# Two-layer graph network with edge MLP and segment-softmax attention

A Trainium2 kernel in raw Bass, and a series of changes to it. Each change is traced through the code, then its result is given.

The printed part is mainly `attention`, which walks 135 chunks of 24 edge columns per partition (16 in the last two) as a first body, a loop of 14 rounds of three bodies, and two last bodies, with three buffers per stream. Sender rows reach `se[b]` by gathers that `gathered[b]` counts against `landed`, except for chosen columns. For a slot in `PATTERN`, the sync and scalar queues fetch 128 rows into `fetched[j]` and the scalar engine copies them into column 23. For a slot in `COPIED`, the vector engine collects columns of `R["sT"]` in `turned[j]`, the tensor engine transposes them into `turn_bank`, and the scalar engine copies that into `se[b]`. The semaphores `fetched_in[j]`, `placed`, `copied`, `copy_turned` and `copy_placed` order these steps, and the scalar engine places both kinds two chunks ahead of their use.

## The inputs

The reference program's inputs, by name, type and shape:

~~~text
x: float32 [12500, 64]
src: int32 [412500]
dst: int32 [412500]
edge_attr_64: float32 [412500, 64]
L0_gnn_W1: float32 [64, 64]
L0_gnn_b1: float32 [64]
L0_gnn_W2: float32 [64, 64]
L0_gnn_b2: float32 [64]
L0_gnn_G1: float32 [64, 64]
L0_gnn_g1: float32 [64]
L0_gnn_G2: float32 [64, 64]
L0_gnn_g2: float32 [64]
L1_gnn_Ws: float32 [64, 4, 16]
L1_gnn_bs: float32 [4, 16]
L1_gnn_Wr: float32 [64, 4, 16]
L1_gnn_br: float32 [4, 16]
L1_gnn_aw: float32 [16]
L1_gnn_ab: float32 [1]
~~~

## The kernel

This version passes the check below. Parts that the changes do not touch are left out, as marked.

~~~python
import concourse.bass as bass
from concourse import mybir
from contextlib import ExitStack
f32 = mybir.dt.float32
bf16 = mybir.dt.bfloat16
i32 = mybir.dt.int32
u8 = mybir.dt.uint8
ALU = mybir.AluOpType
ACT = mybir.ActivationFunctionType
AX = mybir.AxisListType.X
P = 128
N = 12500
F = 64
E = 412500
H = 4
HD = F // H
T = 4
CH = -(-E // (T * P))
RUN = CH * T
LAST = (E - (P - 1) * RUN) // T
E2 = E // 2
HB = 512
BLK = 2 * HB
J = BLK // P
NBLK = -(-E2 // BLK)
PAD_P = 86
PAD = (P * RUN - E) // PAD_P * F
NP, NJ = P, 98
NN = NP * NJ
JB = 7
JQ = (4, 3)
NS = NJ // JB
SR = 4
S1, S2, S3 = 75, 55, 100
Q = 3
NC = 102
ROW = F + 2 * H
HE = HD + 1
TA, B = 24, 3
CA = -(-RUN // TA)
TL = (RUN - (CA - 2) * TA) // 2
EARLY = 8
BEYOND = E2 + NBLK * BLK - P * RUN
GANG = 16
PATTERN = [(0, 0), (0, 2), (1, 0), (1, 2), (2, 0), (2, 2)]
NPICK = len(PATTERN)
ROUND = 3
LEAD = 3
SHARE = 5
SB = (CA // B - 3) // ROUND
PICKS = SB * NPICK + LEAD
COMING = [divmod(LEAD + k, NPICK) for k in range(NPICK)]
SP_ROWS = [(ahead, j, g) for ahead, j in COMING for g in range(SHARE)]
ACT_ROWS = [(ahead, j, g) for ahead, j in COMING for g in range(SHARE, P // GANG)]
SP_FIRST = [(0, j, g) for j in range(LEAD) for g in range(SHARE)]
ACT_FIRST = [(0, j, g) for j in range(LEAD) for g in range(SHARE, P // GANG)]
COPIED = [(0, 2), (2, 2)]
NCOPY = len(COPIED)
COPY_LEAD = 1
COPIES = SB * NCOPY + COPY_LEAD
COPY_ROWS = [(ahead, j, g) for ahead, j in [divmod(COPY_LEAD + k, NCOPY) for k in range(NCOPY)] for g in range(P // GANG)]
COPY_FIRST = [(0, j, g) for j in range(COPY_LEAD) for g in range(P // GANG)]
BIG = 1e30
EPS = 1e-5
HALF = 0.5 + 2.0 ** -24
def width(c):
    return TL if isinstance(c, int) and c >= CA - 2 else TA
def start(c):
    return (CA - 2) * TA + TL if isinstance(c, int) and c == CA - 1 else c * TA
def part(pieces, n, of):
    return pieces[len(pieces) * n // of:len(pieces) * (n + 1) // of]
def narrow(tile, w):
    return tile[:, :, :].rearrange("p a t -> p (a t)")[:, 0:tile.shape[1] * w].rearrange("p (a t) -> p a t", t=w)
class Body:
    def __init__(self, s, u):
        if u >= ROUND:
            s, u = s + 1, u - ROUND
        self.s, self.u, self.i = s, u, s * ROUND + (u + 1)
    def after(self, b):
        return (Body(self.s, self.u + 1), b - B) if b >= B else (self, b)
    def chunk(self, b):
        return self.i * B + b
    def picks(self, b):
        if isinstance(self.s, int) and (self.s < 0 or self.chunk(b) == CA - 1):
            return False
        return (self.u, b) in PATTERN
    def pick(self, b):
        return self.s * NPICK + PATTERN.index((self.u, b))
    def copies(self, b):
        if isinstance(self.s, int) and (self.s < 0 or self.chunk(b) >= CA - 2):
            return False
        return (self.u, b) in COPIED
    def copy(self, b):
        return self.s * NCOPY + COPIED.index((self.u, b))
    def others(self, b):
        return self.picks(b) + self.copies(b)
    def landed(self, b):
        if isinstance(self.s, int) and self.s < 0:
            return 16 * TA
        every = sum(at[1] == b for at in PATTERN + COPIED)
        here = sum(at[1] == b and at[0] <= self.u for at in PATTERN + COPIED)
        if isinstance(self.s, int) and self.chunk(b) >= CA - 2:
            here += TA - TL - ((self.u, b) in PATTERN) - ((self.u, b) in COPIED)
        return self.s * (16 * (TA * ROUND - every)) + 16 * (TA * (self.u + 2) - here)
FIRST, LAST_TWO = Body(-1, ROUND - 1), [Body(SB, 0), Body(SB, 1)]
def column_of(m):
    s, j = divmod(m, NPICK)
    u, b = PATTERN[j]
    return (Body(s, u).chunk(b) + 1) * TA - 1
def copied_column(j):
    return TA - 1 - (COPIED[j] in PATTERN)
def copied_edges(m):
    s, j = divmod(m, NCOPY)
# ... lines 114 to 120 left out
    def __init__(self, eng, sem, base=0):
        self.eng, self.sem, self.base, self.n = eng, sem, base, 0
# ... lines 123 to 126 left out
def edge_mlp(nc, R, A, D):
    with ExitStack() as ctx:
        def sb(name, shape, dt=f32):
            return ctx.enter_context(nc.sbuf_tensor(name, shape, dt))
        def ps(name, shape):
            return ctx.enter_context(nc.psum_tensor(name, shape, f32))
        def sem(name):
            return ctx.enter_context(nc.semaphore(name))
# ... lines 135 to 217 left out
        NI = (NBLK - 2) // 4
        NQ = NC // Q
        FIRST_WEIGHTS, WEIGHTS = 6, 6
# ... lines 221 to 224 left out
        TAIL = E2 - whole_rows
        def row(ap):
            return ap.rearrange("(a n) -> a n", a=1)
# ... lines 228 to 231 left out
        def _(sp):
            one = dict(allow_slow_non_contiguous=True)
            def load(c, b):
                sp.dma_start(edges[b][:, :].unsqueeze(1), edges_d[:, bass.ds(c, 1), :]).then_inc(loaded[b], 16)
            def load_keep(c, b):
                for s in range(2):
                    sp.dma_start(keepb[b][s * F:(s + 1) * F, :], keep_d[s][bass.ds(c, 1), :].to_broadcast([F, BLK])).then_inc(keep_in[b], 16)
            def store(c, b):
                for k in range(2):
# ... lines 241 to 310 left out
        def _(pe):
# ... lines 312 to 335 left out
            def turn_rows(c, m, k):
# ... lines 337 to 339 left out
                for j in range(4):
                    last = nc.tensor.transpose(tr_ps[:, k, j * P:(j + 1) * P], cols[:, 4 * k + j, :], R["ident"][:, :])
                last.then_inc(turned[k], 1)
            def step(c, m, round, first=False, last=False):
                for u in range(2):
# ... lines 345 to 365 left out
        def _(act):
# ... lines 367 to 379 left out
            def to_rows(c, b, pair):
                act.wait_ge(turned[1], c + 1)
                wait(act, stored[b], pair * 32)
                nc.scalar.activation(rows[b][:, :, J // 2:J, :].rearrange("p s j f -> p j s f"),
                                     tr_ps[:, 1, :].rearrange("p (j s f) -> p j s f", s=2, f=F), ACT.Copy).then_inc(rows_ready[1], 1)
            def step(c, m, pair, first=False, last=False):
                hid(c, 1)
# ... lines 387 to 414 left out
        def _(dve):
# ... lines 416 to 419 left out
            def scan(c, m, round, first=False):
# ... lines 421 to 423 left out
                for k in range(2):
                    wait(dve, turned[k], c - 3)
                carry = 0.0 if first else sums[(m + 3) % 4][:, BLK - 1:BLK]
                nc.vector.tensor_tensor_scan(sums[m][:, :], keepb[m][:, :], msg[m % 2][:, :], carry, ALU.mult, ALU.add).then_inc(scanned, 1)
            def to_rows(c, b, pair, first=False):
                dve.wait_ge(turned[0], c + 1)
                if not first:
                    dve.wait_ge(stored[b], pair * 32)
# ... lines 432 to 441 left out
            def find_first(q, n):
                dve.wait_ge(samples_in, 16)
                count(samples[:, :].unsqueeze(1).to_broadcast([P, Q, S1]), count1, q, S1, n)
                nc.vector.tensor_scalar(block1[:, :], count1[:, bass.ds(q * Q, Q)], -1.0, 0.0, ALU.add, ALU.max).then_inc(block1_known, 1)
            def find_second(q, n):
                dve.wait_ge(nodes2_in, q * (16 * Q) + 16 * Q)
                count(nodes2[:, :, :], count2, q, S2, n)
                wait(dve, block2_known, q)
                nc.vector.tensor_scalar(less[:, :], count2[:, bass.ds(q * Q, Q)], -1.0, 0.0, ALU.add, ALU.max).then_inc(less_ready, 1)
                dve.wait_ge(less_ready, q + 1)
                nc.vector.scalar_tensor_tensor(block2[:, :], block1[:, :], float(S2), less[:, :], ALU.mult, ALU.add).then_inc(block2_known, 1)
# ... lines 453 to 462 left out
            def body(i, n, first=False, second=False, third=False):
                early = isinstance(i, int) and i == 0
                for j in range(4):
                    step(i * 4 + (2 + j), (2 + j) % 4, i + j // 2, i * 2 + j // 2, second=early and j < 2)
                    search(i, j, first, second, third, n)
# ... lines 468 to 545 left out
        def _(pool):
            def fetch(q, rows, table, ids, known, sem):
                pool.wait_ge(known, q + 1)
                pool.sem_inc(turn, 1)
                for k in range(Q):
                    pool.indirect_dma_start(out=rows[:, k, :], out_offset=None, in_=table,
                                            in_offset=bass.IndirectOffsetOnAxis(ap=ids[:, k:k + 1], axis=0)).then_inc(sem, 16)
# ... lines 553 to 587 left out
def update_nodes(nc, R, A, D, gathered0):
    with ExitStack() as ctx:
        def sb(name, shape, dt=f32):
            return ctx.enter_context(nc.sbuf_tensor(name, shape, dt))
        def ps(name, shape):
            return ctx.enter_context(nc.psum_tensor(name, shape, f32))
        def sem(name):
            return ctx.enter_context(nc.semaphore(name))
# ... lines 596 to 641 left out
        def _(sp):
            sp.dma_start(R["bias"][:, :], A["L1_gnn_bs"].rearrange("h d -> (h d)").rearrange("(f a) -> f a", a=1)).then_inc(bias_in, 16)
            sp.wait_ge(padded, 1)
            src = A["src"][0:(P - 1) * RUN].rearrange("(p k) -> p k", k=RUN)
            sp.dma_start(R["src"][0:112, :], src[0:112, :]).then_inc(src_in, 16)
            sp.dma_start(R["src"][112:P - 1, :], src[112:P - 1, :]).then_inc(src_in, 16)
            sp.dma_start(R["src"][P - 1:P, 0:LAST * T], A["src"][(P - 1) * RUN:E].rearrange("(a k) -> a k", a=1)).then_inc(src_in, 16)
            sp.wait_ge(padded, 3)
            for tile, first in edges:
                for m, at in enumerate(first):
                    column = A["src"][at::RUN]
                    even = column.shape[0] // GANG
                    sp.dma_start(tile[0:even, m, :], column[0:even * GANG].rearrange("(g q) -> g q", q=GANG), allow_slow_non_contiguous=True)\
                        .then_inc(picks_in, 16)
                    if column.shape[0] < P:
                        sp.dma_start(tile[even:even + 1, m, 0:GANG - 1], column[even * GANG:P - 1].rearrange("(g q) -> g q", g=1),
                                     allow_slow_non_contiguous=True).then_inc(picks_in, 16)
            for k in range(NS):
                sp.wait_ge(sr_ready, k + 1)
                sp.dma_start(s_tab[:, k * JB:(k + 1) * JB, :], sr[k % SR][:, :, 0:F]).then_inc(tabled[k % SR], 16)
            sp.wait_ge(src_in, 48)
            sp.wait_ge(picks_in, 16 * sum(1 + (at + (P - 1) * RUN >= E) for _, first in edges for at in first))
            for b in range(SR):
                sp.wait_ge(tabled[b], 16 * len(range(b, NS, SR)))
        @block.gpsimd
        def _(pool):
            for j in range(NJ):
                pool.indirect_dma_start(out=agg[:, j, :], out_offset=None, in_=sums_d[0:P * RUN, :],
                                        in_offset=bass.IndirectOffsetOnAxis(ap=R["last"][:, j:j + 1], axis=0)).then_inc(agg_in[j // JB], 16)
            for k in range(NS):
                pool.wait_ge(sr_ready, k + 1)
                for m in range(JB):
                    j = k * JB + m
                    pool.indirect_dma_start(out=sums_d, out_offset=bass.IndirectOffsetOnAxis(ap=R["start"][:, j:j + 1], axis=0),
                                            in_=sr[k % SR][:, m, F:2 * F], in_offset=None).then_inc(scattered[k % SR], 16)
            for b in range(SR):
                pool.wait_ge(tabled[b], 16 * len(range(b, NS, SR)))
            for k in range(EARLY):
                pool.indirect_dma_start(out=R["se0"][:, k, :], out_offset=None, in_=D["s_proj"],
                                        in_offset=bass.IndirectOffsetOnAxis(ap=R["src"][:, k:k + 1], axis=0)).then_inc(gathered0, 16)
            for b in range(SR):
                pool.wait_ge(scattered[b], 16 * JB * len(range(b, NS, SR)))
        @block.tensor
        def _(pe):
            nc.tensor.matmul(half_ps[:, 0:F], R["half_state"][:, :], R["ident"][0:F, 0:F], start=True, stop=True).then_inc(half_in_ps, 1)
            for k in range(NS):
                pe.wait_ge(h_ready, k + 1)
                wait(pe, hT_ready, k * len(JQ))
                for j in range(JB):
                    last = nc.tensor.transpose(hT_ps[:, j // 4, (j % 4) * P:(j % 4 + 1) * P], hh[k % 2][:, j, :], R["ident"][:, :])
                last.then_inc(hT_in_ps, 1)
                pe.wait_ge(hT_ready, (k + 1) * len(JQ))
                wait(pe, sr_ready, k)
                for j in range(JB):
                    last = nc.tensor.matmul(pr_ps[:, j // 4, (j % 4) * P:(j % 4 + 1) * P], hT[:, j, :], R["wsr"][:, :], start=True, stop=True)
                last.then_inc(pr_in_ps, 1)
                wait(pe, t_ready, k * len(JQ))
                for q, w in enumerate(JQ):
                    last = nc.tensor.matmul(x_ps[0:F, q * 512:q * 512 + w * P], R["wsr"][:, 0:F],
                                            hT[:, 4 * q:4 * q + w, :].rearrange("f j n -> f (j n)"), start=True, stop=True)
                last.then_inc(t_in_ps, 1)
# ... lines 703 to 733 left out
        def _(dve):
# ... lines 735 to 763 left out
            nc.vector.memset(R["src"][96:P, LAST * T:RUN], 0).then_inc(padded, 1)
            nc.vector.memset(R["picks"][:, :, :], 0).then_inc(padded, 1)
            nc.vector.memset(R["copied"][:, :, :], 0).then_inc(padded, 1)
            pairs = [slice(2 * JB * k, 2 * JB * (k + 1)) for k in range(NS // 2)]
            spread = lambda x: x.unsqueeze(2).to_broadcast([P, 2 * JB, F])
# ... lines 769 to 794 left out
def attention(nc, R, A, D, gathered0, state_rows, states_in):
    with ExitStack() as ctx:
        def sb(name, shape, dt=f32):
            return ctx.enter_context(nc.sbuf_tensor(name, shape, dt))
        def ps(name, shape):
            return ctx.enter_context(nc.psum_tensor(name, shape, f32))
        def sem(name):
            return ctx.enter_context(nc.semaphore(name))
# ... lines 803 to 827 left out
        half = sb("half", [P, 1])
        fetched = [sb(f"fetched{j}", [P, F]) for j in range(NPICK)]
        turned = [sb(f"turned{j}", [F, P]) for j in range(NCOPY)]
        rows = state_rows
        den = [sb(f"den{b}", [P, H, TA]) for b in range(B)]
        held_ps, heads_bank, work_ps, turn_bank = ps("held_ps", [P, 3 * 512]), ps("heads_bank", [P, 512]), ps("work_ps", [P, 3 * 512]), ps("turn_bank", [P, 512])
        ex_bank, lg_bank = heads_bank[:, 0:H * TA], heads_bank[:, 256:256 + H * TA]
        def rneg(w):
            return held_ps[:, 0:F * w].rearrange("p (f t) -> p f t", t=w)
        def lg_ps(w):
            return lg_bank[:, 0:H * w].rearrange("p (h t) -> p h t", h=H)
        def num(w):
            return work_ps[:, 0:F * w].rearrange("p (h d t) -> p h d t", h=H, d=HD)
        def ex_ps(w):
            return ex_bank[:, 0:H * w].rearrange("p (h t) -> p h t", h=H)
        fetched_in = [sem(f"fetched_in{j}") for j in range(NPICK)]
        placed = sem("placed")
        copied = sem("copied")
        copy_turn = sem("copy_turn")
        copy_turned = sem("copy_turned")
        copy_placed = sem("copy_placed")
        heads_in = sem("heads_in")
        heads_out = sem("heads_out")
        prepared = sem("prepared")
        idx_ready = sem("idx_ready")
        turn = sem("turn")
        act_turn = sem("act_turn")
        pe_turn = sem("pe_turn")
        sp_turn = sem("sp_turn")
        gathered = [gathered0] + [sem(f"agathered{b}") for b in range(1, B)]
        rs_in = [sem(f"rs_in{b}") for b in range(B)]
        keepf_ready = sem("keepf_ready")
        kneg_ready = sem("kneg_ready")
        rnew_ready = sem("rnew_ready")
        carried = sem("carried")
        held = sem("held")
        rlast_ready = sem("rlast_ready")
        z_ready = sem("z_ready")
        mish_steps = sem("mish_steps")
        mish_ready = sem("mish_ready")
        scales_ready = sem("scales_ready")
        lg_ready = sem("lg_ready")
# ... lines 870 to 879 left out
        NI = CA // B
        rs_d = D["sums"][0:P * RUN, :].rearrange("(p k) f -> p (k f)", p=P)
        s_bytes = D["s_proj"].rearrange("n f -> (n f)").bitcast(u8).rearrange("(a n) -> a n", a=1)
        st_d = D["states"][0:P * RUN, :].rearrange("(p k) f -> p (k f)", p=P)
        @block.sync
        def _(sp):
            def load(c, b):
                w = width(c)
                sp.dma_start(rs[b][:, 0:w, :].rearrange("p k f -> p (k f)"), rs_d[:, bass.ds(start(c) * F, w * F)]).then_inc(rs_in[b], 16)
            def store(c, b):
                sp.wait_ge(rows_ready, (c + 1) * 3)
                w = width(c)
                sp.dma_start(st_d[:, bass.ds(start(c) * ROW, w * ROW)], rows[b][:, 0:w, :].rearrange("p k f -> p (k f)")).then_inc(stored[b], 16)
            def registers(name):
                return [sp.alloc_register(f"{name}_{q}") for q in range(GANG)]
            def fetch(s, pieces):
                for ahead, j, g in pieces:
                    m = (s + ahead) * NPICK + j
                    if g == 0 and not (isinstance(m, int) and m < NPICK):
                        sp.wait_ge(placed, m + 1)
                        sp.sem_inc(sp_turn, 1)
                    nodes = registers(f"row{'' if isinstance(s, int) else 's'}{ahead}_{j}_{g}")
                    sp.reg_load(nodes, R["picks"][g:g + 1, bass.ds(m, 1), :].rearrange("a i q -> a (i q)"))
                    for q in range(GANG):
                        at = sp.snap(nodes[q], donate=True, min_val=0, max_val=(NN - 1) * 4 * F)
                        sp.dma_start(fetched[j][g * GANG + q:g * GANG + q + 1, :].bitcast(u8), s_bytes[:, bass.ds(at, 4 * F)]).then_inc(fetched_in[j], 16)
            def body(at, last=False):
                first, whole = at is FIRST, at.s == SB if isinstance(at.s, int) else False
                for b in range(B):
                    c = at.chunk(b)
                    if not last:
                        sp.wait_ge(carried, c + 1)
                        load(c + B, b)
                    if not (first and b < 2):
                        store(c - 2, (b + 1) % B)
                    if first:
                        fetch(0, part(SP_FIRST, b, B))
                    elif not whole:
                        fetch(at.s, part(SP_ROWS, at.u * B + b, ROUND * B))
            sp.wait_ge(heads_in, 16)
            sp.dma_start(D["sums"][0:P * RUN, :].rearrange("(p k) f -> p k f", p=P)[:, 0:1, :], heads[:, :].unsqueeze(1)).then_inc(heads_out, 16)
            load(1, 1)
            load(2, 2)
            sp.wait_ge(heads_out, 16)
            load(0, 0)
            sp.wait_ge(prepared, 1)
            body(FIRST)
            with sp.Fori(0, SB) as s:
                for u in range(ROUND):
                    body(Body(s, u))
            body(LAST_TWO[0])
            body(LAST_TWO[1], last=True)
            store(CA - 2, (CA - 2) % B)
            store(CA - 1, (CA - 1) % B)
# ... lines 934 to 959 left out
        def _(pe):
# ... lines 961 to 981 left out
            def body(at, last=False):
                for b in range(B):
                    c = at.chunk(b)
                    pe.wait_ge(mish_ready, c + 1)
                    if not isinstance(c, int):
                        pe.sem_inc(pe_turn, 1)
                    if not (last and b + 1 >= B):
                        spread_keep(c + 1)
                    logits(c)
                    ahead, b2 = at.after(b + 2)
                    if not (last and b + 2 >= B) and ahead.copies(b2):
                        m, j = ahead.copy(b2), COPIED.index((ahead.u, b2))
                        pe.wait_ge(copied, m + 1)
                        pe.sem_inc(pe_turn, 1)
                        pe.wait_ge(copy_placed, m + 1)
                        pe.sem_inc(pe_turn, 1)
                        nc.tensor.transpose(turn_bank[:, 0:F], turned[j][:, :], R["ident"][0:F, 0:F]).then_inc(copy_turned, 1)
            pe.sem_inc(copy_turned, NCOPY)
            pe.wait_ge(prepared, 1)
            spread_keep(0)
            pe.wait_ge(scales_ready, HD)
            body(FIRST)
            with pe.Fori(0, SB) as s:
                for u in range(ROUND):
                    body(Body(s, u))
            body(LAST_TWO[0])
            body(LAST_TWO[1], last=True)
        @block.scalar
        def _(act):
            def kneg(c, b):
                w = width(c)
                keep_c = keep[:, bass.ds(start(c), w)]
                nc.scalar.activation(narrow(knegf[b], w), keep_c.unsqueeze(1).to_broadcast([P, H, w]), ACT.Copy, bias=-BIG, scale=BIG)\
                    .then_inc(kneg_ready, 1)
            def index(c, b):
                w = width(c)
                nc.scalar.activation(idx[b][:, 0:w], R["src"][:, bass.ds(start(c), w)], ACT.Copy).then_inc(idx_ready, 1)
            def tanh(c):
                w = width(c)
                act.wait_ge(z_ready, c + 1)
                nc.scalar.activation(narrow(t1, w), rneg(w), ACT.Tanh, scale=0.5).then_inc(mish_steps, 1)
            def soften(c):
                t = narrow(t1, width(c))
                act.wait_ge(mish_steps, c * 3 + 1)
                nc.scalar.activation(t, t, ACT.Ln, bias=half[:, :], scale=-0.5).then_inc(mish_steps, 1)
                act.wait_ge(mish_steps, c * 3 + 2)
                nc.scalar.activation(t, t, ACT.Tanh, scale=-1.0).then_inc(mish_steps, 1)
            def registers(name):
                return [act.alloc_register(f"{name}_{q}") for q in range(GANG)]
            def fetch(s, pieces):
                for ahead, j, g in pieces:
                    m = (s + ahead) * NPICK + j
                    if g == SHARE and not (isinstance(m, int) and m < NPICK):
                        act.wait_ge(placed, m + 1)
                        act.sem_inc(act_turn, 1)
                    rows_at = registers(f"own{'' if isinstance(s, int) else 's'}{ahead}_{j}_{g}")
                    act.reg_load(rows_at, R["picks"][g:g + 1, bass.ds(m, 1), :].rearrange("a i q -> a (i q)"))
                    for q in range(GANG):
                        at = act.snap(rows_at[q], donate=True, min_val=0, max_val=(NN - 1) * 4 * F)
                        act.dma_start(fetched[j][g * GANG + q:g * GANG + q + 1, :].bitcast(u8), s_bytes[:, bass.ds(at, 4 * F)]).then_inc(fetched_in[j], 16)
            def body(at, last=False):
                if at is FIRST:
                    lots = [part(ACT_FIRST, b, B) for b in range(B)]
                elif isinstance(at.s, int) and at.s == SB:
                    lots = [[] for b in range(B)]
                else:
                    lots = [part(ACT_ROWS, at.u * B + b, ROUND * B) for b in range(B)]
                ahead_s = 0 if at is FIRST else at.s
                for b in range(B):
                    c, first = at.chunk(b), at is FIRST
                    b2 = (b + 2) % B
                    w = width(c)
                    if not last:
                        act.wait_ge(gathered[b], at.landed(b))
                        index(c + B, b)
                    fetch(ahead_s, lots[b])
                    if not (last and b + 1 >= B):
                        tanh(c + 1)
                    act.wait_ge(exin_ready, c + 1)
                    nc.scalar.activation(ex_bank[:, 0:H * w], exin[:, 0:H * w], ACT.Exp).then_inc(ex_ready, 1)
                    nc.scalar.activation(dec[:, 0:H * w + H], decin[:, 0:H * w + H], ACT.Exp).then_inc(dec_ready, 1)
                    act.wait_ge(dec_ready, c + 1)
                    wait(act, rows_ready, c * 3)
                    nc.scalar.activation(num(w), dec[:, 0:H * w].rearrange("p (h t) -> p h t", h=H).unsqueeze(2).to_broadcast([P, H, HD, w]),
                                         ACT.Copy).then_inc(decf_ready, 1)
                    if not (last and b + 1 >= B):
                        soften(c + 1)
                    if not first:
                        act.wait_ge(stored[b], at.i * 16)
                    nc.scalar.activation(rows[b][:, 0:w, H * HE:ROW], narrow(mx[b], w).rearrange("p h t -> p t h"), ACT.Copy).then_inc(rows_ready, 1)
                    if not (last and b + 2 >= B):
                        kneg(c + 2, b2)
                    ahead, _ = at.after(b + 2)
                    if not (last and b + 2 >= B) and ahead.picks(b2):
                        j = PATTERN.index((ahead.u, b2))
                        wait(act, se_used, c)
                        act.wait_ge(fetched_in[j], ahead.s * (16 * P) + 16 * P)
                        nc.scalar.activation(se[b2][:, TA - 1, :], fetched[j][:, :], ACT.Copy).then_inc(placed, 1)
                    if not (last and b + 2 >= B) and ahead.copies(b2):
                        j = COPIED.index((ahead.u, b2))
                        wait(act, se_used, c)
                        act.wait_ge(copy_turned, ahead.copy(b2) + NCOPY + 1)
                        nc.scalar.activation(se[b2][:, copied_column(j), :], turn_bank[:, 0:F], ACT.Copy).then_inc(copy_placed, 1)
                    states = rows[b][:, 0:w, 0:H * HE].rearrange("p t (h e) -> p t h e", e=HE)
                    act.wait_ge(summed, c + 1)
                    nc.scalar.activation(states[:, :, :, 0:HD], num(w).rearrange("p h d t -> p t h d"), ACT.Copy).then_inc(rows_ready, 1)
                    nc.scalar.activation(states[:, :, :, HD], narrow(den[b], w).rearrange("p h t -> p t h"), ACT.Copy).then_inc(rows_ready, 1)
            act.sem_inc(placed, NPICK)
            act.sem_inc(copy_placed, 1)
            act.wait_ge(prepared, 1)
            kneg(0, 0)
            kneg(1, 1)
            tanh(0)
            soften(0)
            body(FIRST)
            with act.Fori(0, SB) as s:
                for u in range(ROUND):
                    body(Body(s, u))
            body(LAST_TWO[0])
            body(LAST_TWO[1], last=True)
        @block.vector
        def _(dve):
            flat = lambda x: x.rearrange("p f t -> p (f t)")
            STEP = 15
            def copy(s, pieces):
                for ahead, j, g in pieces:
                    m = (s + ahead) * NCOPY + j
                    if g == 0:
                        dve.wait_ge(copy_turned, m + 1)
                        dve.sem_inc(copy_turn, 1)
                    nodes = [dve.alloc_register(f"copy{'' if isinstance(s, int) else 's'}{ahead}_{j}_{g}_{q}") for q in range(GANG)]
                    dve.reg_load(nodes, R["copied"][g:g + 1, bass.ds(m, 1), :].rearrange("a i q -> a (i q)"))
                    for q in range(GANG):
                        at = dve.snap(nodes[q], donate=True, min_val=0, max_val=NN - 1)
                        last = nc.vector.tensor_copy(turned[j][:, g * GANG + q:g * GANG + q + 1], R["sT"][:, bass.ds(at, 1)])
                    if g == P // GANG - 1:
                        last.then_inc(copied, 1)
            def receivers(at, b, more=True):
                at, b = at.after(b)
                c = at.chunk(b)
                w = width(c)
                hold, new = rneg(w), narrow(rnew, w)
                dve.wait_ge(rs_in[b], at.i * 16 + 16)
                dve.wait_ge(keepf_ready, c + 1)
                nc.vector.scalar_tensor_tensor(new, hold, 1.0, rs[b][:, 0:w, :].rearrange("p k f -> p f k"),
                                               ALU.subtract, ALU.mult).then_inc(rnew_ready, 1)
                dve.wait_ge(rnew_ready, c + 1)
                wait(dve, rlast_ready, c)
                nc.vector.scalar_tensor_tensor(new[:, :, 0], rs[b][:, 0, :], km1[:, bass.ds(c, 1)], rlast[:, :], ALU.mult, ALU.add)\
                    .then_inc(carried, 1)
                dve.wait_ge(carried, c + 1)
                nc.vector.tensor_tensor_scan(held_ps[:, 0:F * w], held_ps[:, 0:F * w], flat(new), 0.0, ALU.mult, ALU.add)\
                    .then_inc(held, 1)
                dve.wait_ge(held, c + 1)
                if more:
                    nc.vector.tensor_scalar(rlast[:, :], hold[:, :, w - 1], keep0[:, bass.ds(c + 1, 1)], None, ALU.mult).then_inc(rlast_ready, 1)
            def add_senders(at, b, more=True):
                at, b = at.after(b)
                c = at.chunk(b)
                w = width(c)
                dve.wait_ge(gathered[b], at.landed(b))
                if at.picks(b):
                    dve.wait_ge(placed, at.pick(b) + (NPICK + 1))
                if at.copies(b):
                    dve.wait_ge(copy_placed, at.copy(b) + 2)
                if more:
                    dve.wait_ge(rlast_ready, c + 1)
                nc.vector.tensor_tensor(rneg(w), se[b][:, 0:w, :].rearrange("p k f -> p f k"), rneg(w), ALU.subtract).then_inc(z_ready, 1)
            def body(at, last=False):
                if at is FIRST:
                    copy_lots = [part(COPY_FIRST, b, B) for b in range(B)]
                elif isinstance(at.s, int) and at.s == SB:
                    copy_lots = [[] for b in range(B)]
                else:
                    copy_lots = [part(COPY_ROWS, at.u * B + b, ROUND * B) for b in range(B)]
                for b in range(B):
                    c, before = at.chunk(b), (b + 2) % B
                    w, ago = width(c), width(c - 1)
                    end = narrow(mx[before], ago)[:, :, ago - 1]
                    lgs, lgs_b, kneg, top = lg_ps(w), narrow(lgb, w), narrow(knegf[b], w), narrow(mx[b], w)
                    sums, dens = narrow(wse, w).rearrange("p (h d) t -> p h d t", h=H), narrow(dse, w)
                    steps, fade, exs, below = step[:, 0:H * w], decin[:, 0:H * w], ex_ps(w), narrow(den[b], w)
                    ending = last and b == B - 1
                    do = Order(dve, chain, c * STEP + PREP)
                    dve.wait_ge(mish_steps, c * 3 + 3)
                    nc.vector.tensor_tensor(narrow(mish, w), rneg(w), narrow(t1, w), ALU.mult).then_inc(mish_ready, 1)
                    if not ending:
                        dve.wait_ge(mish_ready, c + 1)
                        copy(0 if at is FIRST else at.s, copy_lots[b])
                        receivers(at, b + 1, more=not (last and b + 2 == B))
                        add_senders(at, b + 1, more=not (last and b + 2 == B))
                    dve.wait_ge(lg_ready, c + 1)
                    do(nc.vector.tensor_scalar(lgs_b, lgs, R["ab"][:, :], None, ALU.add))
                    do(nc.vector.scalar_tensor_tensor(lgs_b[:, :, 0], end, kn0[:, bass.ds(c, 1)], lgs_b[:, :, 0],
                                                      ALU.add, ALU.max))
                    dve.wait_ge(kneg_ready, c + 1)
                    if at is not FIRST:
                        dve.wait_ge(rows_ready, (c - B) * 3 + 3)
                    do(nc.vector.tensor_tensor_scan(flat(top), flat(kneg), flat(lgs_b), 0.0, ALU.add, ALU.max))
                    do(nc.vector.tensor_tensor(steps[:, 1:], flat(top)[:, 0:H * w - 1], flat(kneg)[:, 1:], ALU.add))
                    do(nc.vector.tensor_tensor(fade, steps, flat(top), ALU.subtract))
                    do(nc.vector.scalar_tensor_tensor(decin[:, H * w:H * w + H], end, kn0[:, bass.ds(c, 1)], top[:, :, 0],
                                                      ALU.add, ALU.subtract))
                    do(nc.vector.scalar_tensor_tensor(exin[:, 0:H * w], flat(lgs), R["ab"][:, :], flat(top), ALU.add, ALU.subtract))
                    dve.sem_inc(exin_ready, 1)
                    dve.wait_ge(ex_ready, c + 1)
                    do(nc.vector.tensor_copy(dens, exs))
                    nc.vector.tensor_tensor(sums, se[b][:, 0:w, :].rearrange("p k (h d) -> p h d k", h=H),
                                            exs.unsqueeze(2).to_broadcast([P, H, HD, w]), ALU.mult).then_inc(se_used, 1)
                    dve.wait_ge(dec_ready, c + 1)
                    do(nc.vector.tensor_tensor(tmp[:, :, :], nlast[:, :, :], dec[:, H * w:H * w + H].unsqueeze(2).to_broadcast([P, H, HE]), ALU.mult))
                    do(nc.vector.tensor_tensor(dens[:, :, 0], dens[:, :, 0], tmp[:, :, HD], ALU.add))
                    dve.wait_ge(se_used, c + 1)
                    do(nc.vector.tensor_tensor(sums[:, :, :, 0], sums[:, :, :, 0], tmp[:, :, 0:HD], ALU.add))
                    do(nc.vector.tensor_tensor_scan(flat(below), dec[:, 0:H * w], flat(dens), 0.0, ALU.mult, ALU.add))
                    do(nc.vector.tensor_copy(nlast[:, :, HD], below[:, :, w - 1]))
                    dve.wait_ge(decf_ready, c + 1)
                    do(nc.vector.tensor_tensor_scan(work_ps[:, 0:F * w], work_ps[:, 0:F * w], flat(narrow(wse, w)), 0.0, ALU.mult, ALU.add))
                    do(nc.vector.tensor_copy(nlast[:, :, 0:HD], num(w)[:, :, :, w - 1]))
                    dve.sem_inc(summed, 1)
                    assert do.n == STEP, do.n
            do = Order(dve, chain)
            do(nc.vector.tensor_scalar(R["picks"][:, :, :], R["picks"][:, :, :], 4 * F, None, ALU.mult))
            do(nc.vector.tensor_copy(ident16[:, :], R["ident"][:, :]))
            do(nc.vector.memset(half[:, :], HALF))
# ... lines 1207 to 1216 left out
            do(nc.vector.memset(step[:, 0:1], -BIG))
            dve.sem_inc(prepared, 1)
            PREP = do.n
            for d in range(HD):
                nc.vector.tensor_scalar(scaled[:, d, :], R["ident"][:, :], R["aw"][:, d:d + 1], None, ALU.mult).then_inc(scales_ready, 1)
            receivers(FIRST, 0)
            add_senders(FIRST, 0)
            body(FIRST)
            with dve.Fori(0, SB) as s:
                for u in range(ROUND):
# ... lines 1227 to 1232 left out
def finish(nc, R, A, D, out, states_in, ABW=F + H):
    with ExitStack() as ctx:
        def sb(name, shape, dt=f32):
            return ctx.enter_context(nc.sbuf_tensor(name, shape, dt))
        def ps(name, shape):
            return ctx.enter_context(nc.psum_tensor(name, shape, f32))
        def sem(name):
            return ctx.enter_context(nc.semaphore(name))
# ... lines 1241 to 1271 left out
        def _(sp):
            with sp.Fori(0, NS // 2) as i:
                for b in range(2):
                    sp.wait_ge(res_ready, i * 2 + b + 1)
                    sp.dma_start(out_v[:, bass.ds((i * 2 + b) * JB, JB), :], res[b][:, :, :]).then_inc(out_done[b], 16)
            for b in range(2):
                sp.wait_ge(out_done[b], 16 * NS // 2)
        @block.gpsimd
        def _(pool):
            at = lambda ap: bass.IndirectOffsetOnAxis(ap=ap, axis=0)
            for b in range(B):
                pool.wait_ge(states_in[b], 16 * (CA // B))
            pool.indirect_dma_start(out=got[:, :], out_offset=None, in_=D["states"], in_offset=at(R["mend"][:, :])).then_inc(got_in, 16)
            pool.wait_ge(mended, 1)
            pool.indirect_dma_start(out=D["states"], out_offset=at(R["mend"][:, :]), in_=got[:, :], in_offset=None).then_inc(mended_out, 16)
            pool.wait_ge(mended_out, 16)
            for k in range(NS):
                wait(pool, taken, k - 1)
                for m in range(JB):
                    pool.indirect_dma_start(out=q[k % 2][:, m, :], out_offset=None, in_=D["states"],
                                            in_offset=at(R["end"][:, k * JB + m:k * JB + m + 1])).then_inc(gathered[k % 2], 16)
        @block.tensor
        def _(pe):
            ident = R["ident"]
            pe.wait_ge(pe_do, 1)
            nc.tensor.transpose(a_ps[0:H, 0:P], R["state"][:, F + H:ROW], ident[:, :])
            nc.tensor.transpose(b_ps[0:H, 0:P], drop[:, :], ident[:, :]).then_inc(pe_did, 1)
            pe.wait_ge(pe_do, 2)
            nc.tensor.transpose(a_ps[:, 0:H], mx_t[:, 0:P], ident[0:H, 0:H])
            nc.tensor.transpose(b_ps[:, 0:H], mx_t[:, 1:P + 1], ident[0:H, 0:H]).then_inc(pe_did, 1)
            pe.wait_ge(pe_do, 3)
            nc.tensor.transpose(a_ps[0:ABW, 0:P], add[:, :], ident[:, :])
            nc.tensor.transpose(b_ps[0:ABW, 0:P], mul[:, :], ident[:, :]).then_inc(pe_did, 1)
            pe.wait_ge(pe_do, 4)
            nc.tensor.transpose(a_ps[:, 0:ABW], cin_t[:, 0:P], ident[0:ABW, 0:ABW]).then_inc(pe_did, 1)
        @block.scalar
        def _(act):
            for k in range(2):
                act.wait_ge(act_do, k + 1)
                nc.scalar.activation(e[:, :, :], e[:, :, :], ACT.Exp).then_inc(act_did, 1)
# ... lines 1312 to 1361 left out
def gnn_program(nc, A, out):
    D = {
        "keep": nc.dram_tensor("keep", [E2 + NBLK * BLK], bf16).ap(),
        "samples": nc.dram_tensor("samples", [S1, S2], i32).ap(),
        "firsts": nc.dram_tensor("firsts", [S1], i32).ap(),
        "sums": nc.dram_tensor("sums", [P * RUN + NN, F], f32).ap(),
        "states": nc.dram_tensor("states", [P * RUN, ROW], f32).ap(),
        "s_proj": nc.dram_tensor("s_proj", [NN, F], f32).ap(),
    }
    with ExitStack() as ctx:
# ... lines 1372 to 1380 left out
        R = {k: ctx.enter_context(nc.sbuf_tensor(f"r_{k}", s, d)) for k, (s, d) in shapes.items()}
        edge_mlp(nc, R, A, D)
        for name, shape, dt in [("sT", [F, NN], f32), ("copied", [P // GANG, COPIES, GANG], i32), ("bias", [F, 1], f32)]:
            R[name] = ctx.enter_context(nc.sbuf_tensor(f"r_{name}", shape, dt))
        gathered0 = ctx.enter_context(nc.semaphore("agathered0"))
        update_nodes(nc, R, A, D, gathered0)
        states_in = [ctx.enter_context(nc.semaphore(f"states_in{b}")) for b in range(B)]
        state_rows = [ctx.enter_context(nc.sbuf_tensor(f"arows{b}", [P, TA, ROW], f32)) for b in range(B)]
        attention(nc, R, A, D, gathered0, state_rows, states_in)
        finish(nc, R, A, D, out, states_in)
_INS = ["x", "src", "dst", "edge_attr_64", "L0_gnn_W1", "L0_gnn_b1", "L0_gnn_W2", "L0_gnn_b2", "L0_gnn_G1", "L0_gnn_g1",
        "L0_gnn_G2", "L0_gnn_g2", "L1_gnn_Ws", "L1_gnn_bs", "L1_gnn_Wr", "L1_gnn_br", "L1_gnn_aw", "L1_gnn_ab"]
def kernel(**inputs):
# ... lines 1394 to 1398 left out
    for name in _INS:
# ... lines 1400 to 1405 left out
        args[name] = nc.dram_tensor(f"in_{name}", a.shape, mybir.dt.from_np(a.dtype), kind="ExternalInput").ap()
    out = nc.dram_tensor("out_0", (NN, F), f32, kind="ExternalOutput").ap()
# ... lines 1408 to 1411 left out
~~~

## The check

Each version is built for the chip and then run in the instruction-level simulator with its race detector on. The run must end, and the outputs must be finite and agree with the reference within bounds. A version can fail by a data race (a PSUM bank conflict among them), a semaphore race, a deadlock, NaN or inf, wrong values, a read of memory that it has not written, or a refusal by the build. The simulator fills memory that was never written with NaN and refuses most reads of bytes that still belong to an earlier tile.

## Change 1, to the kernel above

~~~diff
--- before.py
+++ after.py
@@ -42,11 +42,11 @@
 EARLY = 8
 BEYOND = E2 + NBLK * BLK - P * RUN
 GANG = 16
-PATTERN = [(0, 0), (0, 2), (1, 0), (1, 2), (2, 0), (2, 2)]
+PATTERN = [(0, 0), (1, 0), (1, 2), (2, 2)]
 NPICK = len(PATTERN)
 ROUND = 3
-LEAD = 3
-SHARE = 5
+LEAD = 2
+SHARE = P // GANG
 SB = (CA // B - 3) // ROUND
 PICKS = SB * NPICK + LEAD
 COMING = [divmod(LEAD + k, NPICK) for k in range(NPICK)]
~~~

The change cuts `PATTERN` to four slots, sets `LEAD` to 2 and raises `SHARE` to `P // GANG`, so that the sync queue issues every row of a pick. Two things are to be checked: whether `fetched_in[j]` reaches its full count before each `placed` copy, and whether `PICKS`, `landed` and `copied_column` agree with the slots that `picks` and `copies` still name, the last chunks included.

`SP_FIRST` now holds 2 picks of 8 pieces and `SP_ROWS` 4 picks of 8; `ACT_ROWS` and `ACT_FIRST` are empty. A piece issues 16 transfers of +16, so a pick adds 8·16·16 = 2048 to `fetched_in[j]`, exactly the awaited `16 * P`. The 32 pieces of a round finish their picks in steps 2, 4, 6 and 8, and the scalar engine places them in steps 3, 6, 7 and 10. The `store` in a sync step needs only scalar work of two steps before, and sync step 1 of `FIRST`, which completes pick 0 for the placing in scalar step 1, has no `store`, so no circle forms. `sp.wait_ge(placed, m + 1)`, with 4 credits, protects `fetched[j]` until pick m-4 is copied out.

In round 14 `picks` names (0, 0) and (1, 0), because (1, 2) is chunk 134; indices 56 and 57 fit `PICKS` = 58. For `b` equal to 2, `others` gives 1, 1, 2 and `landed` subtracts 1, 2, 4 cumulatively. At chunk 134 it subtracts 2 + 8 - 1 = 9: one column of chunk 131 and eight of width. `copied_column` gives 23 for (0, 2), which has no pick, and 22 for (2, 2), whose pick takes 23.

Verdict: it passes the check.

Result: the version passed the check.

## Change 2, on top of change 1

~~~diff
--- before.py
+++ after.py
@@ -851,7 +851,6 @@
         prepared = sem("prepared")
         idx_ready = sem("idx_ready")
         turn = sem("turn")
-        act_turn = sem("act_turn")
         pe_turn = sem("pe_turn")
         sp_turn = sem("sp_turn")
         gathered = [gathered0] + [sem(f"agathered{b}") for b in range(1, B)]
@@ -1026,26 +1025,26 @@
                 nc.scalar.activation(t, t, ACT.Ln, bias=half[:, :], scale=-0.5).then_inc(mish_steps, 1)
                 act.wait_ge(mish_steps, c * 3 + 2)
                 nc.scalar.activation(t, t, ACT.Tanh, scale=-1.0).then_inc(mish_steps, 1)
-            def registers(name):
-                return [act.alloc_register(f"{name}_{q}") for q in range(GANG)]
-            def fetch(s, pieces):
+            def copy(s, pieces):
                 for ahead, j, g in pieces:
-                    m = (s + ahead) * NPICK + j
-                    if g == SHARE and not (isinstance(m, int) and m < NPICK):
-                        act.wait_ge(placed, m + 1)
-                        act.sem_inc(act_turn, 1)
-                    rows_at = registers(f"own{'' if isinstance(s, int) else 's'}{ahead}_{j}_{g}")
-                    act.reg_load(rows_at, R["picks"][g:g + 1, bass.ds(m, 1), :].rearrange("a i q -> a (i q)"))
+                    m = (s + ahead) * NCOPY + j
+                    if g == 0:
+                        act.wait_ge(copy_turned, m + 1)
+                        act.sem_inc(copy_turn, 1)
+                    nodes = [act.alloc_register(f"copy{'' if isinstance(s, int) else 's'}{ahead}_{j}_{g}_{q}") for q in range(GANG)]
+                    act.reg_load(nodes, R["copied"][g:g + 1, bass.ds(m, 1), :].rearrange("a i q -> a (i q)"))
                     for q in range(GANG):
-                        at = act.snap(rows_at[q], donate=True, min_val=0, max_val=(NN - 1) * 4 * F)
-                        act.dma_start(fetched[j][g * GANG + q:g * GANG + q + 1, :].bitcast(u8), s_bytes[:, bass.ds(at, 4 * F)]).then_inc(fetched_in[j], 16)
+                        at = act.snap(nodes[q], donate=True, min_val=0, max_val=NN - 1)
+                        last = nc.scalar.activation(turned[j][:, g * GANG + q:g * GANG + q + 1], R["sT"][:, bass.ds(at, 1)], ACT.Copy)
+                    if g == P // GANG - 1:
+                        last.then_inc(copied, 1)
             def body(at, last=False):
                 if at is FIRST:
-                    lots = [part(ACT_FIRST, b, B) for b in range(B)]
+                    copy_lots = [part(COPY_FIRST, b, B) for b in range(B)]
                 elif isinstance(at.s, int) and at.s == SB:
-                    lots = [[] for b in range(B)]
+                    copy_lots = [[] for b in range(B)]
                 else:
-                    lots = [part(ACT_ROWS, at.u * B + b, ROUND * B) for b in range(B)]
+                    copy_lots = [part(COPY_ROWS, at.u * B + b, ROUND * B) for b in range(B)]
                 ahead_s = 0 if at is FIRST else at.s
                 for b in range(B):
                     c, first = at.chunk(b), at is FIRST
@@ -1054,7 +1053,7 @@
                     if not last:
                         act.wait_ge(gathered[b], at.landed(b))
                         index(c + B, b)
-                    fetch(ahead_s, lots[b])
+                    copy(ahead_s, copy_lots[b])
                     if not (last and b + 1 >= B):
                         tanh(c + 1)
                     act.wait_ge(exin_ready, c + 1)
@@ -1103,19 +1102,6 @@
         def _(dve):
             flat = lambda x: x.rearrange("p f t -> p (f t)")
             STEP = 15
-            def copy(s, pieces):
-                for ahead, j, g in pieces:
-                    m = (s + ahead) * NCOPY + j
-                    if g == 0:
-                        dve.wait_ge(copy_turned, m + 1)
-                        dve.sem_inc(copy_turn, 1)
-                    nodes = [dve.alloc_register(f"copy{'' if isinstance(s, int) else 's'}{ahead}_{j}_{g}_{q}") for q in range(GANG)]
-                    dve.reg_load(nodes, R["copied"][g:g + 1, bass.ds(m, 1), :].rearrange("a i q -> a (i q)"))
-                    for q in range(GANG):
-                        at = dve.snap(nodes[q], donate=True, min_val=0, max_val=NN - 1)
-                        last = nc.vector.tensor_copy(turned[j][:, g * GANG + q:g * GANG + q + 1], R["sT"][:, bass.ds(at, 1)])
-                    if g == P // GANG - 1:
-                        last.then_inc(copied, 1)
             def receivers(at, b, more=True):
                 at, b = at.after(b)
                 c = at.chunk(b)
@@ -1148,12 +1134,6 @@
                     dve.wait_ge(rlast_ready, c + 1)
                 nc.vector.tensor_tensor(rneg(w), se[b][:, 0:w, :].rearrange("p k f -> p f k"), rneg(w), ALU.subtract).then_inc(z_ready, 1)
             def body(at, last=False):
-                if at is FIRST:
-                    copy_lots = [part(COPY_FIRST, b, B) for b in range(B)]
-                elif isinstance(at.s, int) and at.s == SB:
-                    copy_lots = [[] for b in range(B)]
-                else:
-                    copy_lots = [part(COPY_ROWS, at.u * B + b, ROUND * B) for b in range(B)]
                 for b in range(B):
                     c, before = at.chunk(b), (b + 2) % B
                     w, ago = width(c), width(c - 1)
@@ -1167,7 +1147,6 @@
                     nc.vector.tensor_tensor(narrow(mish, w), rneg(w), narrow(t1, w), ALU.mult).then_inc(mish_ready, 1)
                     if not ending:
                         dve.wait_ge(mish_ready, c + 1)
-                        copy(0 if at is FIRST else at.s, copy_lots[b])
                         receivers(at, b + 1, more=not (last and b + 2 == B))
                         add_senders(at, b + 1, more=not (last and b + 2 == B))
                     dve.wait_ge(lg_ready, c + 1)
~~~

The change moves `copy` from the vector engine to the scalar engine, where it takes the place of `fetch`, and removes `act_turn`. Two things are to be checked: whether the scalar engine's waits on `copy_turned`, in `copy` and before `copy_placed`, can always be met by earlier work, and whether the sync queue alone issues all rows of `fetched[j]` that `fetched_in[j]` counts.

The 16 pieces of `COPY_ROWS`, spread over nine steps, complete slot (2, 2) in step 4 and the next round's (0, 2) in step 8; `COPY_FIRST` completes copy 0 within `FIRST`. The transposes come two chunks ahead, in steps 6 and 9, so `copied` is raised by scalar work already done. Placing copy m waits for `copy_turned` at m + 3, and `copy` for m + 2, later in scalar order, waits for the same m + 3. Copies 0 and 1 use the two credits. The transpose also needs `copy_placed` at m + 1: one credit plus m earlier placings. The tensor engine calls `logits(c)` before these waits, so the scalar engine's `exin_ready` wait does not hang on the transpose. No wait looks ahead.

`SHARE` is 8, so the sync lists cover `g` 0 to 7 and one pick adds 8·16·16 = 2048, the full `16 * P`. The removed scalar `fetch` had only empty lists, and `act_turn` was raised inside it. Sync finishes picks in steps 2, 4, 6 and 8, ahead of placings in 3, 6, 7 and 10.

Verdict: it passes the check.

Result: the version passed the check.

## Change 3, on top of change 2

~~~diff
--- before.py
+++ after.py
@@ -51,10 +51,8 @@
 PICKS = SB * NPICK + LEAD
 COMING = [divmod(LEAD + k, NPICK) for k in range(NPICK)]
 SP_ROWS = [(ahead, j, g) for ahead, j in COMING for g in range(SHARE)]
-ACT_ROWS = [(ahead, j, g) for ahead, j in COMING for g in range(SHARE, P // GANG)]
 SP_FIRST = [(0, j, g) for j in range(LEAD) for g in range(SHARE)]
-ACT_FIRST = [(0, j, g) for j in range(LEAD) for g in range(SHARE, P // GANG)]
-COPIED = [(0, 2), (2, 2)]
+COPIED = [(0, 2), (1, 2), (2, 1), (2, 2)]
 NCOPY = len(COPIED)
 COPY_LEAD = 1
 COPIES = SB * NCOPY + COPY_LEAD
~~~

The change widens `COPIED` from two slots to four and deletes the lists `ACT_ROWS` and `ACT_FIRST`. Two things are to be checked: whether `COPY_ROWS` has the scalar engine finish each `turned[j]` no later than the step whose `copy_turned` wait needs it, and whether `landed` and `copied_column` still give every column of `se[b]` one writer, now that `b` equal to 1 has a copied slot.

`COPY_ROWS` now has 32 pieces, eight each for slots (1, 2), (2, 1), (2, 2) and the next (0, 2). Over nine steps they end in steps 2, 4, 6 and 8. The `copy_turned` waits for those slots stand in steps 3, 5, 6 and 9. The tightest is step 6, where `copy(ahead_s, copy_lots[b])` is at the head of the step and the wait is near its end, so the copy precedes it in scalar order. Each `copy` start waits for the transpose of m - 4, already awaited when that copy was placed; the first four use the credits of `NCOPY`.

For `b` equal to 1, only (2, 1) is special: `others` is 1, `landed` has `every` 1, and the column is 23 because no pick shares it. For `b` equal to 2 the slots take one, two and two columns, cumulatively 1, 3, 5: (0, 2) copies to 23, the others to 22 beside a pick in 23. Chunk 134 subtracts 3 + 8 - 2 = 9, as neither `picks` nor `copies` applies there. `COPIES` is 57, and the last index used is 56.

Verdict: it passes the check.

Result: the version passed the check.

## Change 4, on top of change 2

~~~diff
--- before.py
+++ after.py
@@ -51,10 +51,8 @@
 PICKS = SB * NPICK + LEAD
 COMING = [divmod(LEAD + k, NPICK) for k in range(NPICK)]
 SP_ROWS = [(ahead, j, g) for ahead, j in COMING for g in range(SHARE)]
-ACT_ROWS = [(ahead, j, g) for ahead, j in COMING for g in range(SHARE, P // GANG)]
 SP_FIRST = [(0, j, g) for j in range(LEAD) for g in range(SHARE)]
-ACT_FIRST = [(0, j, g) for j in range(LEAD) for g in range(SHARE, P // GANG)]
-COPIED = [(0, 2), (2, 2)]
+COPIED = [(0, 2), (1, 2), (2, 1), (2, 2)]
 NCOPY = len(COPIED)
 COPY_LEAD = 1
 COPIES = SB * NCOPY + COPY_LEAD
@@ -851,6 +849,7 @@
         prepared = sem("prepared")
         idx_ready = sem("idx_ready")
         turn = sem("turn")
+        act_turn = sem("act_turn")
         pe_turn = sem("pe_turn")
         sp_turn = sem("sp_turn")
         gathered = [gathered0] + [sem(f"agathered{b}") for b in range(1, B)]
~~~

The change widens `COPIED` to four slots, deletes `ACT_ROWS` and `ACT_FIRST`, and declares the semaphore `act_turn` again. Two things are to be checked: whether the single `turn_bank` is emptied, as `copy_placed` counts, before each of the four transposes per round overwrites it, and whether no remaining code depends on the deleted lists or on increments of `act_turn`.

Before transpose m the tensor engine runs `pe.wait_ge(copy_placed, m + 1)`. The count starts with one credit, so the wait is met when placings 0 to m - 1 are complete, and `turn_bank` has been read out. The scalar engine reads it only after `copy_turned` reaches m + 5, with four credits. The Trainium skill's page "PSUM — Partial Sum Buffer" makes two engines on one bank and quadrant at once an error; here they alternate strictly. Transposes and placings share steps 0, 3, 5 and 6 of a round, so the transpose in step 6 needs no placing later than the one in step 5. `COPY_ROWS` completes the tiles in steps 2, 4, 6 and 8, the third at the head of the step whose end awaits it.

In the version it starts from, the scalar `body` cuts `copy_lots` from `COPY_FIRST` and `COPY_ROWS`; its former readings of `ACT_FIRST` and `ACT_ROWS` went with `fetch`. The increment of `act_turn` stood in that function too, so the name is only declared, as the kernel above declares it. `COPIES` = 14·4 + 1 = 57 holds the last index, 56.

Verdict: it passes the check.

Result: the version passed the check.

## Change 5, on top of change 2

~~~diff
--- before.py
+++ after.py
@@ -42,19 +42,17 @@
 EARLY = 8
 BEYOND = E2 + NBLK * BLK - P * RUN
 GANG = 16
-PATTERN = [(0, 0), (1, 0), (1, 2), (2, 2)]
+PATTERN = [(0, 0), (0, 2), (1, 0), (1, 2), (2, 0), (2, 2)]
 NPICK = len(PATTERN)
 ROUND = 3
-LEAD = 2
-SHARE = P // GANG
+LEAD = 3
+SHARE = 5
 SB = (CA // B - 3) // ROUND
 PICKS = SB * NPICK + LEAD
 COMING = [divmod(LEAD + k, NPICK) for k in range(NPICK)]
 SP_ROWS = [(ahead, j, g) for ahead, j in COMING for g in range(SHARE)]
-ACT_ROWS = [(ahead, j, g) for ahead, j in COMING for g in range(SHARE, P // GANG)]
 SP_FIRST = [(0, j, g) for j in range(LEAD) for g in range(SHARE)]
-ACT_FIRST = [(0, j, g) for j in range(LEAD) for g in range(SHARE, P // GANG)]
-COPIED = [(0, 2), (2, 2)]
+COPIED = [(0, 2), (1, 2), (2, 1), (2, 2)]
 NCOPY = len(COPIED)
 COPY_LEAD = 1
 COPIES = SB * NCOPY + COPY_LEAD
~~~

The change restores the six-slot `PATTERN`, `LEAD` of 3 and `SHARE` of 5, widens `COPIED` to four slots, and deletes `ACT_ROWS` and `ACT_FIRST`. Two things are to be checked: whether `COPY_ROWS` completes each `turned[j]` before the tensor engine's `copied` wait needs it, and whether all `P` rows of `fetched[j]` have an issuing engine, so that `fetched_in[j]` reaches the count awaited.

`COPY_ROWS` has 32 pieces in nine steps and completes its four tiles in steps 2, 4, 6 and 8; the transposes stand in steps 3, 5, 6 and 9. The scalar `copy` call heads each step, so this place holds. The first transpose belongs to the step of chunk 3.

`SP_FIRST` takes `range(SHARE)`, that is `g` 0 to 4. In the version it starts from, the scalar engine has no `fetch`, so rows 80 to 127 of `fetched[0]` have no issuer. Pick 0 brings `fetched_in[0]` to 5·16·16 = 1280. In `FIRST` with `b` equal to 1, the scalar engine places chunk 3's pick and waits for `16 * P` = 2048.

By then `rows_ready` is 4: three for chunk 0 and one for chunk 1. In `Body(0, 0)` with `b` equal to 0 the sync engine calls `store` for chunk 1, which waits for 6. Its next rows for `fetched[0]` come in step 4 of that round, behind this store and behind `placed` at 7, of which 6 are credits. Each engine waits for the other: a deadlock.

Verdict: it deadlocks.

Result: the version deadlocked.

~~~text
DeadlockException: Deadlock detected!
simulate(): machine quiescent with 9 timeline(s) still parked — deadlock:
  Core 0: ACT waits for SP, SP waits for ACT.
  The program has branches, so an instruction said to be still to come may never run.
  Core 0: ACT is stuck at I-7300 (Activation, kernel.py:1076): fetched_in0 (Sem198) is 1280 and must be >= 2048. SP I-4442 (DMACopy, kernel.py:902) would add 16, but comes 305 instructions after I-13240, where SP is stuck; 79 more instructions would add to it.
  Core 0: SP is stuck at I-13240 (FusedRegOps, just before kernel.py:889): rows_ready (Sem239) is 4 and must be >= 6. ACT I-7302 (Activation, kernel.py:1084) would add 1, but comes 1 instruction after I-7300, where ACT is stuck; 49 more instructions would add to it.
[cut]
~~~
